# A change to a kernel

A Trainium2 kernel in raw Bass. Each change is traced through the code before it is run; then its result is given, and at the end why.

## The inputs

From the reference program:

~~~python
kernel_name = 'mk_seq_postln_d2_jaxref_r8_2be78f'
~~~

The reference program's inputs, by name, type and shape:

~~~text
L0_attn_x: float32 [1, 1024, 512]
L0_attn_A_log: float32 [512, 16]
L0_attn_D: float32 [512]
L0_attn_x_proj_w: float32 [48, 512]
L0_attn_dt_proj_w: float32 [512, 16]
L0_attn_dt_proj_b: float32 [512]
L0_ffn_W_gate: float16 [1792, 512]
L0_ffn_W_up: float16 [1792, 512]
L0_ffn_W_down: float16 [512, 1792]
L1_attn_wq: float32 [512, 512]
L1_attn_wk: float32 [512, 512]
L1_attn_wv: float32 [512, 512]
L1_attn_wo: float32 [512, 512]
L1_ffn_gate_qweight: int32 [64, 1376]
L1_ffn_gate_scales: float16 [4, 1376]
L1_ffn_gate_zeros: int32 [4, 172]
L1_ffn_up_qweight: int32 [64, 1376]
L1_ffn_up_scales: float16 [4, 1376]
L1_ffn_up_zeros: int32 [4, 172]
L1_ffn_down_qweight: int32 [172, 512]
L1_ffn_down_scales: float16 [11, 512]
L1_ffn_down_zeros: int32 [11, 64]
~~~

## The kernel

This version passes the check below. Parts that the changes do not touch are left out, as marked.

~~~python
import concourse.bass as bass
from concourse import mybir
from contextlib import ExitStack
import itertools
P = 128
T = 1024
TT = T // P
D = 512
DC = D // P
NS = 16
DTR = 16
F0 = 1792
# ... lines 13 to 16 left out
NH = 32
HD = D // NH
NP = NH // 2
GH = 4
NG = NH // GH
HALF = 512
# ... lines 23 to 31 left out
class Tally:
    def __init__(self, eng, sem):
        self.eng, self.sem, self.at = eng, sem, 0
    def done(self, ins):
        ins.then_inc(self.sem, 1)
        self.at = self.at + 1
        self.eng.wait_ge(self.sem, self.at)
    def loop(self, i, per):
        self.base = self.at
        self.at = self.base + i * per
    def end(self, passes, per):
        self.at = self.base + passes * per
def build(nc, x_fm, a_log, d_skip, xw, dtw, wg0, wu0, wd0, wq, wk, wv, wo,
# ... lines 45 to 49 left out
    ds = bass.ds
    ctx = ExitStack()
    with ctx:
# ... lines 53 to 57 left out
        def small(name, shape, dt=f32):
            return ctx.enter_context(nc.sbuf_tensor(name, shape, dt))
        def sem(name):
            return ctx.enter_context(nc.semaphore(name))
        ps = ctx.enter_context(nc.psum_tensor("ps", [P, 8, HALF], f32))
        def banks(a, n):
            return ps[:, a:a + n, :].rearrange("p b n -> p (b n)")
# ... lines 65 to 80 left out
        wd0_sb = view(186, M0 * D, f16).rearrange("p (m d) -> p m d", m=M0)
        xtok = view(16, TT * D, f32).rearrange("p (i d) -> p i d", i=TT)
# ... lines 83 to 88 left out
        wraw = view(0, 2 * DC * D, f32).rearrange("p (b c d) -> p b c d", b=2, c=DC)
        wsp = view(120, 4 * 2 * DC * D, f16).rearrange("p (w s c d) -> p w s c d", w=4, s=2, c=DC)
        ident_sb = small("ident_sb", [P, P])
        ident64 = small("ident64", [P, SUB], f16)
        b_tok = small("b_tok", [P, TT, NS], f16)
        c_dram = nc.dram_tensor("c_rows", [NS, T], f32, kind="Internal").ap()
        alog_sb = small("alog_sb", [P, DC, NS])
        negA = small("negA", [P, DC, NS])
        dskip_sb = small("dskip_sb", [P, DC])
        series_sb = small("series_sb", [P, 1])
        square_sb = small("square_sb", [P, 1])
        xw_sb = small("xw_sb", [P, DC, 2 * NS + DTR])
        dtw_sb = small("dtw_sb", [2 * NS + DTR + 1, D])
        xn = view(152, 2 * D, f32).rearrange("p (b d) -> p b d", b=2)
        st6 = small("st6", [P, 6])
        mv = small("mv", [P, 2, 2])
        eps_sb = small("eps_sb", [P, 1])
        sdev = small("sdev", [P, 2])
        rstd = small("rstd", [P, 2])
        shift = small("shift", [P, 2])
        tok_stack = view(0, 2 * NH * 64, f16).rearrange("p (w h d) -> p w h d", w=2, h=NH)
        rot_a = view(188, 2 * D, f32).rearrange("p (w h d) -> p w h d", w=2, h=NH)
        rot_b = view(192, 2 * D, f32).rearrange("p (w h d) -> p w h d", w=2, h=NH)
        q_st = view(48, NP * T, f16).rearrange("p (r t) -> p r t", r=NP)
        k_st = view(80, NP * T, f16).rearrange("p (r t) -> p r t", r=NP)
        v_tok = view(156, TT * D, f32).rearrange("p (i d) -> p i d", i=TT)
# ... lines 115 to 118 left out
        o_tok = view(32, TT * D, f32).rearrange("p (i d) -> p i d", i=TT)
# ... lines 120 to 128 left out
        cos_sb = small("cos_sb", [P, TT, HD])
        sin_sb = small("sin_sb", [P, TT, HD])
        mask_sb = view(156, 2 * P, f32).rearrange("p (s n) -> p s n", s=2)
        picks_sb = view(157, 2 * P, f32).rearrange("p (s n) -> p s n", s=2)
        mask_b = small("mask_b", [P, 2, P], bf16)
        picks_b = small("picks_b", [P, 2, P], bf16)
        b_parts = [x[:].rearrange("p s n -> p (s n)").bitcast(f32).rearrange("p (q n) -> p q n", q=TT) for x in (mask_b, picks_b)]
        ident_h = small("ident_h", [P, P], f16)
        skips = small("skips", [P, DC, SUB])
# ... lines 138 to 177 left out
        def exp_units(half, j):
            lo, hi = query_cols(half, j)
            return [(0, 1)] if 2 * (hi - lo) <= HALF else [(0,), (1,)]
# ... lines 181 to 185 left out
        START = {'s': 36, 'k': 0, 't': 1, 'o': -1, 'v': -2, 'n': 1}
        def attention_order():
            of_group = {
# ... lines 189 to 192 left out
                "t": [("turn", half) for half in range(2)],
                "o": [("out", half) for half in range(2)]}
            order = []
            for period in range(-2, NG + 2):
                taken = dict.fromkeys(of_group, 0)
                for letter in PATTERN:
                    steps = of_group[letter]
                    g, at = divmod(period * len(steps) + START[letter] + taken[letter], len(steps))
                    taken[letter] += 1
                    kind, half, *rest = steps[at]
# ... lines 203 to 206 left out
                        order.append(("keep", g, half))
            return order
        ORDER = attention_order()
        IN_RING = [step for step in ORDER if step[0] in ("search", "turn", "out")]
        RING_AT = {step: EARLY + n for n, step in enumerate(IN_RING)}
        def ring_bank(n):
            return n % 2 if n < EARLY else (n - EARLY) % RING
        NB = 2 * DC + DC
        w_words = [view(kb, NB * P, i32) for kb in (156, 162)]
        w_scales = [view(kb, NB * P, f16) for kb in (168, 171)]
        w_zeros = [view(kb, NB * P // PACK, i32) for kb in (180, 181)]
        w_nib = view(182, NB * P, i32)
        w_full = view(80, NB * P, f32)
        z_nib = view(196, NB * P // 2, f16).bitcast(u8)
        o_half = view(198, D, f16)
        gu = [view(kb, 2 * 2 * DC * P, f16).rearrange("p (s b n) -> p s b n", s=2, b=2 * DC) for kb in (56, 60)]
        wd1 = view(124, 2 * M1 * D, f16).rearrange("p (s m d) -> p s m d", s=2, m=M1)
        h1h = view(102, M1 * T, f16).rearrange("p (m t) -> p m t", m=M1)
        h1l = view(32, M1 * T, f16).rearrange("p (m t) -> p m t", m=M1)
        sg1 = view(0, 2 * T, f32).rearrange("p (b t) -> p b t", b=2)
        h132 = view(8, 2 * T, f32).rearrange("p (b t) -> p b t", b=2)
        shift_sb = small("shift_sb", [P, 1], i32)
        ld_shift = sem("ld_shift")
        ld_w1 = [sem("ld_w1_0"), sem("ld_w1_1")]
        w1_nib, w1_full, w1_scaled, w1_high, w1_low = (
# ... lines 232 to 237 stand in the diff
        warm_set = sem("warm_set")
        ld_wraw = [sem(f"ld_wraw{w}") for w in range(4)]
        consts_made = sem("consts_made")
        xp_done, dtin_done, negA_done = sem("xp_done"), sem("dtin_done"), sem("negA_done")
        dtl_done, z_abs, softlog, dt_done = sem("dtl_done"), sem("z_abs"), sem("softlog"), sem("dt_done")
        c_stored = sem("c_stored")
        def part_of(rows, k):
            return rows.rearrange("p (r k t) -> p k r t", r=2, k=2)[:, k]
        def whole(c):
            return c + 2
        c_loaded = [sem(f"c_loaded{n}") for n in range(NS)]
        b_kept, b_turned, b_high, diag_built, ident64_made = (
            sem("b_kept"), sem("b_turned"), sem("b_high"), sem("diag_built"), sem("ident64_made"))
        b_low, b_copied = sem("b_low"), sem("b_copied")
        diag_by_act, diag_by_pool = sem("diag_by_act"), sem("diag_by_pool")
        ACT_PIECES = {2: (6, 0), 3: (6, 1), 4: (8, 0), 5: (8, 1), 8: (11, 0), 9: (11, 1), 10: (14, 0), 11: (14, 1)}
        POOL_PIECES = {1: (7, 0), 3: (7, 1), 5: (12, 0), 7: (12, 1), 9: (15, 0), 11: (15, 1)}
        BUILT = {0: (2,), 1: (4,), 2: (5,), 4: (9,), 5: (10,), 6: (13,)}
        BY_DVE = [0, 1] + [n for later in BUILT.values() for n in later]
        BY_ACT = [n for n, e in ACT_PIECES.values() if e]
        BY_POOL = [3] + [n for n, e in POOL_PIECES.values() if e]
        skips_made, y_last = sem("skips_made"), sem("y_last")
        z_pos, dtx_done, dtx_turned, tok_high_done, tok_low_done = (
            sem("z_pos"), sem("dtx_done"), sem("dtx_turned"), sem("tok_high_done"), sem("tok_low_done"))
        dA_done, dbx_done, scan_done, hc_done = sem("dA_done"), sem("dbx_done"), sem("scan_done"), sem("hc_done")
        y_added, y_taken = sem("y_added"), sem("y_taken")
        POOL_SUMS = DC * NS - 2
        def squares(c):
            return dt_[:, c % 2, :] if c == 1 else banks(DT_BANK[c], 2)
        x_kept = sem("x_kept")
        ln_in, ln_taken, var_done, sdev_done, x_normed = sem("ln_in"), sem("ln_taken"), sem("var_done"), sem("sdev_done"), sem("x_normed")
# ... lines 269 to 279 left out
        dve_own, act_own = sem("dve_own"), sem("act_own")
        block = ctx.enter_context(nc.Block())
        @block.sync
        def _(sp):
# ... lines 284 to 286 left out
            for dst, src in ((dtw_sb[2 * NS:, :], dtw), (ident_sb[:], ident), (dskip_sb[:], d_skip),
                             (alog_sb[:], a_log.rearrange("(c p) n -> p c n", p=P))):
                sp.dma_start(dst, src).then_inc(ld_small, 16)
# ... lines 290 to 303 left out
            sp.wait_ge(ln_in, TT)
            for w, src in enumerate((wq, wk, wv, wo)):
                if w >= 2:
                    sp.wait_ge(w_low, w - 1)
                sp.dma_start(wraw[:, w % 2], src.rearrange("(c p) d -> p c d", p=P)).then_inc(ld_wraw[w], 16)
            for dst, src in ((cos_sb[:], cos.rearrange("(i p) d -> p i d", p=P)),
                             (sin_sb[:], sin.rearrange("(i p) d -> p i d", p=P))):
                sp.dma_start(dst, src).then_inc(ld_tab, 16)
# ... lines 312 to 315 left out
            def put_rows(g, half):
                sp.wait_ge(ring_read, RING_AT["turn", g, half] + 1)
# ... lines 318 to 320 left out
            def load_words(m, slot):
                sp.dma_start(w_words[slot][:], w1_q[ds(m, 1)].rearrange("m r n -> (m r) n")).then_inc(ld_w1[slot], 16)
                sp.dma_start(w_zeros[slot][:], w1_z[ds(m, 1), :].broadcast_to([P, NB * P // PACK])).then_inc(ld_w1[slot], 16)
            def load_scales(m, slot):
                sp.dma_start(w_scales[slot][:], w1_s[ds(m, 1), :].broadcast_to([P, NB * P])).then_inc(ld_w1[slot], 16)
# ... lines 326 to 338 left out
            with sp.Fori(1, M1 // 2) as k:
# ... lines 340 to 346 left out
            for t in range(TT):
                sp.wait_ge(x_normed, 3 * TT + t + 1)
# ... lines 349 to 352 left out
        def _(pe):
            pe.wait_ge(warm_set, 1)
            for _ in range(9):
                nc.tensor.matmul(banks(0, 1), warm[:, 0:P], warm[:], start=True, stop=True)
# ... lines 357 to 371 left out
            def dt_linear(c, halves=(0, 1)):
                for h in halves:
                    last = nc.tensor.matmul(banks(DT_BANK[c] + h, 1), dtw_sb[2 * NS:, c * P:(c + 1) * P],
# ... lines 375 to 443 left out
                        residual(c)
                    if n == LAG + 1 and c:
                        pe.wait_ge(y_taken, c)
                        residual(c)
                    for lag in SUM_LAGS[c > 0].get(n, (LAG,)):
                        if i >= lag:
                            add_y(i - lag)
            for n in range(NS - LAG, NS):
                add_y((DC - 1) * NS + n)
            def norm_stage(ln, make, turn=True, straight=False, between=None):
                def produce(t, u, first):
                    if not first:
                        pe.wait_ge(ln_taken if ln else x_normed, TT * max(ln - 1, 0) + t + 1 - len(LN_BANKS[ln]))
                    make(t, LN_BANKS[ln][t % 4] if ln == 0 else u).then_inc(ln_in, 1)
                def turn_tile(t, u, first):
                    pe.wait_ge(x_normed, TT * ln + t + 1)
                    if not first:
                        pe.wait_ge(xl_done, TT * ln + t - 1)
                    for c in range(DC):
                        last = nc.tensor.transpose(ps[:, 2 + u, c * P:(c + 1) * P], xn[:, u, c * P:(c + 1) * P], ident_sb[:])
                    last.then_inc(x_turned, 1)
                produce(0, 0, True)
                produce(1, 1, True)
                for t in range(2, TT if straight else 4):
                    produce(t, t % 2, ln == 0 and t < 4)
# ... lines 469 to 479 stand in the diff
                    turn_tile(TT - 2, 0, False)
                    turn_tile(TT - 1, 1, False)
            def turn_residual(t, u):
                for c in range(DC):
                    last = nc.tensor.transpose(ps[:, u, c * P:(c + 1) * P], xT[:, c, t * P:(t + 1) * P], ident_sb[:])
                return last
            def project(w, src_h, src_l, t, bank, signal):
                for c in range(DC):
                    for part, s in ((src_h, 0), (src_l, 0), (src_h, 1)):
                        last = nc.tensor.matmul(banks(bank, 1), part[:, c, ds(t * P, P)], wsp[:, w, s, c, :],
                                                start=(c == 0 and part is src_h and s == 0), stop=(c == DC - 1 and s == 1))
                return last.then_inc(signal, 1) if signal is not None else last
            def first_projections():
                pe.wait_ge(xl_done, TT + 1)
                pe.wait_ge(w_low, 4)
                project(0, xh, xl, 0, qkv_bank(0, 0), q_proj)
                project(1, xh, xl, 0, qkv_bank(0, 1), k_proj)
            def gate_up0(n, lo=0, hi=HALF):
                h, m = divmod(n, M0)
                gate, up = unit_banks(unit0_slot(n))
                before = unit0_before(n)
                for w, bank, free, signal in ((wg0_sb, gate, silu_done, gate_done), (wu0_sb, up, h_done, up_done)):
                    if before is not None:
                        pe.wait_ge(free, before + 1)
                    for c in range(DC):
                        for part in (xh, xl):
                            last = nc.tensor.matmul(banks(bank, 1)[:, lo:hi], w[:, c, m * P:(m + 1) * P], part[:, c, h * HALF + lo:h * HALF + hi],
                                                    start=(c == 0 and part is xh), stop=(c == DC - 1 and part is xl))
                    if hi == HALF:
                        last.then_inc(signal, 1)
            def turn_first(t):
                if t >= 4:
                    pe.wait_ge(x_normed, (1, 2, 5, 6)[t - 4])
                pe.wait_ge(y_taken, DC + t // 4)
                pe.wait_ge(y_last, 1 + t // 4)
                turn_residual(t, LN_BANKS[0][t]).then_inc(ln_in, 1)
            def turn_normed(t):
                pe.wait_ge(x_normed, t + 1)
# ... lines 518 to 548 left out
            def down0(t, u):
                for m in range(M0):
# ... lines 551 to 556 left out
                    for part in (hh, hl):
                        last = nc.tensor.matmul(banks(u, 1), part[:, m, ds(t * P, P)], wd0_sb[:, m, :],
# ... lines 559 to 563 left out
            turned = banks(6, 2).bitcast(f16)
# ... lines 565 to 578 left out
            def search(g, half, k, n):
                i, key, w, heads = SEARCH[half][k]
                bank = ring_slot(n)
                for at, (r, b) in enumerate(heads):
                    rows = slice(64 * b, 64 * b + 64)
                    dst = ps[:, bank, at * w:at * w + w]
# ... lines 585 to 621 left out
            def keys(g, half, j, pairs, e):
# ... lines 623 to 626 left out
                lo, hi = query_cols(half, j)
                for at, r in enumerate(pairs):
                    for b in range(2):
                        rows = slice(64 * b, 64 * b + 64)
                        last = nc.tensor.matmul(ps[:, 3 + 2 * (e % 2) + b, at * (hi - lo):(at + 1) * (hi - lo)],
                                                k_st[rows, 2 * g + r, j * P:(j + 1) * P], q_st[rows, 2 * g + r, lo:hi], start=True, stop=True)
                last.then_inc(st_full, 1)
            def values(g, half, j):
# ... lines 635 to 642 left out
                lo, hi = query_cols(half, j)
                for a in range(GH):
                    last = nc.tensor.matmul(ps[32 * a:32 * a + 32, 7, lo - HALF * half:HALF], v_ring[g % 2][:, j, a, :],
                                            p_t[n % 4][:, a, 0:hi - lo], start=(j == 0), stop=(j == 4 * half + 3))
                last.then_inc(pv_step, 1)
            def turn_out(g, half, n):
                pe.wait_ge(o_kept, 2 * g + half + 1)
                bank = ring_slot(n)
                for b in range(4):
                    i = 4 * half + b
                    last = nc.tensor.transpose(ps[:, bank, b * P:(b + 1) * P], o_raw[:, i * P:(i + 1) * P], ident_sb[:])
# ... lines 654 to 658 left out
            for kind, g, half, *at in ORDER:
                if kind == "keys":
                    keys(g, half, *at, e)
                    e += 1
                elif kind == "values":
                    values(g, half, *at)
                elif kind == "search":
                    search(g, half, *at, RING_AT[kind, g, half, *at])
                elif kind == "turn":
# ... lines 668 to 677 left out
            def second_out(t):
                pe.wait_ge(ol_done, t + 1 if t < 2 else TT)
                if t >= 4:
                    pe.wait_ge(ln_taken, TT + t - 3)
                project(3, oh, ol, t, LN_BANKS[2][t % 4], None).then_inc(ln_in, 1)
            def second_turn(t):
                pe.wait_ge(x_normed, 2 * TT + t + 1)
# ... lines 685 to 689 left out
            def gate_up1(m, u, halves=(0, 1), first=False, only=(0, 1), chunks=tuple(range(DC))):
                for w, bank, free, signal in ((0, 4 - 4 * u, silu1_done, gate1_done), (1, 6 - 4 * u, h1_done, up1_done)):
# ... lines 692 to 695 left out
                    for c in chunks:
                        for s, part in ((0, x3h), (0, x3l), (1, x3h)):
                            for h in halves:
                                last = nc.tensor.matmul(banks(bank + h, 1), gu[u][:, s, w * DC + c, :],
                                                        part[:, c, h * HALF:(h + 1) * HALF],
                                                        start=(c == 0 and s == 0 and part is x3h), stop=(c == DC - 1 and s == 1))
                    if halves != (0,):
                        last.then_inc(signal, 1)
            for t in range(4):
                second_out(t)
            for t in range(4):
                second_turn(t)
                second_out(t + 4)
            second_turn(4)
            pe.wait_ge(w1_low, 1)
            pe.wait_ge(xl_done, 2 * TT + TT // 2)
            gate_up1(0, 0, (0,), first=True, only=(0,))
            second_turn(5)
            second_turn(6)
            pe.wait_ge(ln_taken, TT + 7)
            gate_up1(0, 0, (0,), first=True, only=(1,), chunks=(0, 1))
            second_turn(7)
            gate_up1(0, 0, (0,), first=True, only=(1,), chunks=(2, 3))
            pe.wait_ge(xl_done, 3 * TT)
            gate_up1(0, 0, (1,), first=True)
            for m in range(1, 3):
                pe.wait_ge(w1_low, m + 1)
                gate_up1(m, m % 2, first=(m == 1))
            with pe.Fori(1, M1 // 2) as k:
# ... lines 725 to 736 stand in the diff
            pe.wait_ge(h1l_done, M1 - 1)
            norm_stage(3, down1, turn=False)
        @block.scalar
        def _(act):
            own = Tally(act, act_own)
            nc.scalar.preload_act_table_set("natural_log_exp_and_others")
            act.wait_ge(consts_made, 4)
            def keep_dt_in(k):
                act.wait_ge(xp_done, k + 1)
                nc.scalar.copy(part_of(dt_in[2 * NS:2 * NS + DTR, :], k),
                               ps[2 * NS:2 * NS + DTR, 6 + k, :].rearrange("p (r t) -> p r t", r=2)).then_inc(dtin_done, 1)
            def soft_first(k, part):
                e, d, small, log = (part_of(x, k) for x in (e_[:], dt_[:, 0, :], small_e[:], log_e[:]))
                if part == 0:
                    act.wait_ge(dtl_done, k + 1)
                    nc.scalar.activation(e, ps[:, DT_BANK[0] + k, :].rearrange("p (r t) -> p r t", r=2), ACT.Abs).then_inc(z_abs, 1)
                    act.wait_ge(z_abs, k + 1)
                    own.done(nc.scalar.activation(e, e, ACT.Exp, scale=-1.0))
                elif part == 1:
                    nc.scalar.activation(d, e, ACT.Square, bias=square_sb[:], scale=3.0 ** -0.5).then_inc(softlog, 1)
                else:
                    nc.scalar.activation(small, e, ACT.Relu, bias=series_sb[:], scale=-1.0).then_inc(softlog, 1)
                    nc.scalar.activation(log, e, ACT.Ln, bias=1.0).then_inc(softlog, 1)
            def soft_log(c, part):
                if part == 0:
                    act.wait_ge(dtl_done, whole(c))
                    act.wait_ge(dt_done, whole(c - 1))
                    nc.scalar.activation(e_[:], banks(DT_BANK[c], 2), ACT.Abs).then_inc(z_abs, 1)
                    act.wait_ge(z_abs, whole(c))
                    own.done(nc.scalar.activation(e_[:], e_[:], ACT.Exp, scale=-1.0))
                elif part == 1:
                    if c > 1:
                        act.wait_ge(z_pos, c)
                    nc.scalar.activation(squares(c), e_[:], ACT.Square, bias=square_sb[:], scale=3.0 ** -0.5).then_inc(softlog, 1)
                elif part == 4:
                    nc.scalar.activation(small_e[:], e_[:], ACT.Relu, bias=series_sb[:], scale=-1.0).then_inc(softlog, 1)
                elif part == 2:
                    nc.scalar.activation(log_e[:], e_[:], ACT.Ln, bias=1.0).then_inc(softlog, 1)
                else:
                    act.wait_ge(dtx_turned, whole(c - 1))
                    nc.scalar.activation(dtx[:], banks(DT_BANK[c], 2), ACT.Relu).then_inc(z_pos, 1)
            def tok_high(c):
                act.wait_ge(dtx_turned, whole(c))
                nc.scalar.copy(dtx_tok[c % 2][:, 0].rearrange("p q d -> p (q d)"), banks(TURN_BANK[c], 2)).then_inc(tok_high_done, 1)
# ... lines 781 to 786 left out
            def tok_high_first(k):
                act.wait_ge(dtx_turned, k + 1)
                nc.scalar.copy(dtx_tok[0][:, 0, 4 * k:4 * k + 4, :].rearrange("p q d -> p (q d)"), banks(TURN_BANK[0] + k, 1)).then_inc(tok_high_done, 1)
            keep_dt_in(0)
            act.wait_ge(ld_small, 4 * 16)
            own.done(nc.scalar.activation(negA[:], alog_sb[:], ACT.Exp))
# ... lines 793 to 802 left out
            for c in range(DC):
                act.wait_ge(dt_done, whole(c))
                def step(n):
# ... lines 806 to 808 left out
                    nc.scalar.activation(dA[i % 3][:], dt_[:, c % 2, :], ACT.Exp, scale=negA[:, c, n:n + 1]).then_inc(dA_done, 1)
                def diag_piece(n, e):
                    if n == BY_ACT[0] and e == 0:
                        act.wait_ge(b_copied, 2)
                    for q in range(TT):
                        last = nc.scalar.activation(diag[n][:, e, q, :], ident64[:], ACT.Identity, scale=b_parts[e][:, q, n:n + 1])
# ... lines 815 to 836 left out
            def norm_stage(ln, turn=True):
                def high(t, u):
                    act.wait_ge(x_turned, TT * ln + t + 1)
                    nc.scalar.copy(XH[ln][:, :, ds(t * P, P)], ps[:, 2 + u, :].rearrange("p (c t) -> p c t", c=DC)).then_inc(xh_done, 1)
                def root(t, u):
                    act.wait_ge(var_done, TT * ln + t + 1)
                    nc.scalar.activation(sdev[:, u:u + 1], mv[:, u, 1:2], ACT.Sqrt, bias=eps_sb[:]).then_inc(sdev_done, 1)
                root(0, 0)
                root(1, 1)
                with act.Fori(0, TT // 2 - 1) as k:
                    for u in range(2):
                        if turn:
                            high(2 * k + u, u)
                        root(2 * k + u + 2, u)
                if turn:
# ... lines 852 to 854 left out
            def first_root(t):
                act.wait_ge(var_done, t + 1)
                nc.scalar.activation(sdev[:, t % 2:t % 2 + 1], mv[:, t % 2, 1:2], ACT.Sqrt, bias=eps_sb[:]).then_inc(sdev_done, 1)
            def first_normalise(t):
                u = t % 2
                act.wait_ge(shift_made, t + 1)
                if t >= 2:
                    act.wait_ge(x_kept, t - 1)
                    act.wait_ge(x_turned, t - 1)
                nc.scalar.activation(xn[:, u, :], banks(LN_BANKS[0][t], 1), ACT.Identity, bias=shift[:, u:u + 1],
                                     scale=rstd[:, u:u + 1]).then_inc(x_normed, 1)
# ... lines 866 to 871 left out
            def gate_taken(n):
# ... lines 873 to 875 left out
                nc.scalar.activation(sg[:, n % 4, :], banks(unit_banks(unit0_slot(n))[0], 1), ACT.Silu).then_inc(silu_done, 1)
# ... lines 877 to 912 left out
            def keep_queries(t):
                act.wait_ge(q_turned, t + 1)
                nc.scalar.copy(q_st[:, :, ds(t * P, P)], banks(6, 2).bitcast(f16).rearrange("p (r t) -> p r t", r=NP)).then_inc(q_kept, 1)
            def stack(t, first):
# ... lines 917 to 924 left out
                nc.scalar.mul(v_tok[:, t, :], banks(qkv_bank(t, 2), 1), 1.0 / WS).then_inc(v_kept, 1)
# ... lines 926 to 931 left out
            def keep_out(g, half):
# ... lines 933 to 935 left out
                nc.scalar.copy(o_raw[:, half * HALF:(half + 1) * HALF], banks(7, 1)).then_inc(o_kept, 1)
            def exponentials(g, half, j, pairs, e):
# ... lines 938 to 941 left out
                lo, hi = query_cols(half, j)
                bank, w = 3 + 2 * (e % 2), hi - lo
                if len(pairs) == 1:
                    dst, src = p_t[n % 4][:, 2 * pairs[0]:2 * pairs[0] + 2, 0:w], ps[:, bank:bank + 2, 0:w]
                else:
                    dst = p_t[n % 4][:, :, 0:w].rearrange("p (r b) w -> p b r w", r=2)
                    src = ps[:, bank:bank + 2, 0:2 * w].rearrange("p b (r w) -> p b r w", r=2)
                nc.scalar.activation(dst, src, ACT.Exp, scale=float(HD) ** -0.5).then_inc(exp_done, 1)
            e = 0
            for kind, g, half, *at in ORDER:
                if kind == "keys":
                    exponentials(g, half, *at, e)
# ... lines 954 to 962 left out
            def weights_high(m, u, first=False):
# ... lines 964 to 967 left out
                nc.scalar.mul(wd1[:, 0, m, :], w_full[:, 2 * DC * P:], WS).then_inc(w1_high, 1)
            weights_high(1, 1, True)
            def second_root(t):
                act.wait_ge(var_done, 2 * TT + t + 1)
                nc.scalar.activation(sdev[:, t % 2:t % 2 + 1], mv[:, t % 2, 1:2], ACT.Sqrt, bias=eps_sb[:]).then_inc(sdev_done, 1)
            def second_normalise(t):
                u = t % 2
                act.wait_ge(shift_made, TT + t + 1)
                act.wait_ge(x_kept, 2 * TT + t - 1)
                if t >= 2:
                    act.wait_ge(x_turned, 2 * TT + t - 1)
                nc.scalar.activation(xn[:, u, :], xtok[:, t, :], ACT.Identity, bias=shift[:, u:u + 1],
                                     scale=rstd[:, u:u + 1]).then_inc(x_normed, 1)
# ... lines 981 to 995 left out
            def ffn1(m, u, first):
# ... lines 997 to 999 left out
                nc.scalar.activation(sg1[:, u, :], banks(4 - 4 * u, 2), ACT.Silu, scale=1.0 / WS).then_inc(silu1_done, 1)
# ... lines 1001 to 1005 left out
            with act.Fori(1, M1 // 2) as k:
# ... lines 1007 to 1010 left out
            norm_stage(3, turn=False)
        @block.gpsimd
        def _(pool):
            def diag_piece(n, e):
                mask64 = ident64[:].unsqueeze(1).broadcast_to([P, TT, SUB])
                ins = nc.gpsimd.tensor_tensor(diag[n][:, e], mask64, b_parts[e][:, :, n:n + 1].broadcast_to([P, TT, SUB]), ALU.mult)
# ... lines 1017 to 1021 left out
            for c in range(DC):
                for n in range(NS):
# ... lines 1024 to 1031 left out
                    nc.gpsimd.tensor_tensor(hC[i % 4][:], hst[i % 3][:], c_all[:, n, :], ALU.mult).then_inc(hc_done, 1)
                    if c == 0 and n in POOL_PIECES:
                        diag_piece(*POOL_PIECES[n])
            def keep(ln):
                with pool.Fori(0, TT // 2) as k:
                    for u in range(2):
                        pool.wait_ge(x_normed, TT * ln + 2 * k + u + 1)
                        nc.gpsimd.tensor_copy(xtok[:, 2 * k + u, :], xn[:, u, :]).then_inc(x_kept, 1)
# ... lines 1040 to 1049 left out
            def stack(t):
                for w in range(2):
                    pool.wait_ge(roped, 2 * t + w + 1)
                    nc.gpsimd.tensor_tensor(rot_a[:, w], rot_a[:, w], rot_b[:, w], ALU.add).then_inc(rope_summed, 1)
                for w in range(2):
                    pool.wait_ge(stack_high, 2 * t + w + 1)
                    at = 16 if w == 0 else 32
                    nc.gpsimd.tensor_tensor(tok_stack[:, w, :, at:at + HD], rot_a[:, w], tok_stack[:, w, :, 0:HD],
                                            ALU.subtract).then_inc(stack_low, 1)
            with pool.Fori(0, TT) as t:
# ... lines 1060 to 1076 left out
            for g in range(NG):
                for j in range(TT):
# ... lines 1079 to 1081 left out
                    if j == 3 and g == NG - 1:
                        pool.wait_ge(w1_full, 1)
                        nc.gpsimd.tensor_tensor(w_full[:], w_full[:], w_scales[0][:], ALU.mult).then_inc(w1_scaled, 1)
            pool.wait_ge(w1_full, 2)
            nc.gpsimd.tensor_tensor(w_full[:], w_full[:], w_scales[1][:], ALU.mult).then_inc(w1_scaled, 1)
            keep(2)
            with pool.Fori(1, M1 // 2) as k:
                for u in range(2):
                    pool.wait_ge(w1_full, 2 * k + u + 1)
                    nc.gpsimd.tensor_tensor(w_full[:], w_full[:], w_scales[u][:], ALU.mult).then_inc(w1_scaled, 1)
            pool.wait_ge(w1_full, M1)
            nc.gpsimd.tensor_tensor(w_full[:], w_full[:], w_scales[0][:], ALU.mult).then_inc(w1_scaled, 1)
        @block.vector
        def _(dve):
            own = Tally(dve, dve_own)
# ... lines 1097 to 1102 left out
            nc.vector.tensor_tensor(ident64[:], ident_sb[:, 0:SUB], ident_sb[:, SUB:P], ALU.add).then_inc(ident64_made, 1)
            nc.vector.tensor_scalar(dskip_sb[:], dskip_sb[:], 1.0, None, ALU.add).then_inc(consts_made, 1)
            dve.wait_ge(ident64_made, 1)
            dve.wait_ge(consts_made, 5)
            for c in range(DC):
                nc.vector.tensor_scalar(skips[:, c, :], ident64[:], dskip_sb[:, c:c + 1], None, ALU.mult).then_inc(skips_made, 1)
# ... lines 1109 to 1112 left out
            def first_dt(k, part):
                e, d, small, log = (part_of(x, k) for x in (e_[:], dt_[:, 0, :], small_e[:], log_e[:]))
                if part == 0:
                    dve.wait_ge(softlog, 3 * k + 1)
                    own.done(nc.vector.scalar_tensor_tensor(d, d, 13.0 / 16, e, ALU.add, ALU.mult))
                elif part == 1:
                    dve.wait_ge(softlog, 3 * k + 3)
                    own.done(nc.vector.copy_predicated(log, small.bitcast(mybir.dt.uint16), d))
                elif part == 2:
                    nc.vector.scalar_tensor_tensor(d, ps[:, DT_BANK[0] + k, :].rearrange("p (r t) -> p r t", r=2), 0.0, log,
                                                   ALU.max, ALU.add).then_inc(dt_done, 1)
                else:
                    dve.wait_ge(dt_done, k + 1)
                    at = lambda x: x.rearrange("p (r q t) -> p r q t", r=2, q=TT)[:, :, 4 * k:4 * k + 4, :]
                    nc.vector.tensor_tensor(dtx[:, k * HALF:(k + 1) * HALF].rearrange("p (q r t) -> p r q t", q=TT // 2, r=2),
                                            at(dt_[:, 0, :]), at(xT[:, 0, :]), ALU.mult).then_inc(dtx_done, 1)
# ... lines 1129 to 1137 left out
            def build_diag(n):
                mask64 = ident64[:].unsqueeze(1).broadcast_to([P, TT, SUB])
                nc.vector.tensor_tensor(diag[n][:, 0], mask64, b_all[:, :, n:n + 1].broadcast_to([P, TT, SUB]), ALU.mult)
                nc.vector.tensor_tensor(diag[n][:, 1], mask64, b_rest[:, :, n:n + 1].broadcast_to([P, TT, SUB]),
                                        ALU.mult).then_inc(diag_built, 1)
            def make_dt(c, part):
                d = dt_[:, c % 2, :]
                if part == 0:
                    dve.wait_ge(softlog, 3 * whole(c) - 2)
                    own.done(nc.vector.scalar_tensor_tensor(d, squares(c), 13.0 / 16, e_[:], ALU.add, ALU.mult))
                elif part == 1:
                    dve.wait_ge(softlog, 3 * whole(c))
                    own.done(nc.vector.copy_predicated(log_e[:], small_e[:].bitcast(mybir.dt.uint16), d))
                elif part == 2:
                    dve.wait_ge(z_pos, c)
                    nc.vector.tensor_tensor(d, dtx[:], log_e[:], ALU.add).then_inc(dt_done, 1)
                else:
                    dve.wait_ge(dt_done, whole(c))
                    nc.vector.tensor_tensor(dtx[:].rearrange("p (q r t) -> p r q t", q=TT, r=2), d.rearrange("p (r q t) -> p r q t", q=TT, r=2),
                                            xT[:, c, :].rearrange("p (r q t) -> p r q t", q=TT, r=2), ALU.mult).then_inc(dtx_done, 1)
            def scan(n, c):
# ... lines 1159 to 1163 left out
                nc.vector.tensor_tensor_scan(hst[i % 3][:], dA[i % 3][:], banks(2 * (i % 2), 2), 0.0, ALU.mult, ALU.add).then_inc(scan_done, 1)
            def take_last():
                dve.wait_ge(y_added, NS * DC)
                for h in range(2):
                    nc.vector.tensor_copy(xT[SUB:P, DC - 1, h * HALF:(h + 1) * HALF], ps[SUB * h:SUB * h + SUB, 7, :]).then_inc(y_last, 1)
            def last_products():
                for i in range(POOL_SUMS, DC * NS):
# ... lines 1171 to 1175 left out
                    nc.vector.tensor_tensor(hC[i % 4][:], hst[i % 3][:], c_all[:, n, :], ALU.mult).then_inc(hc_done, 1)
            def tok_low(c):
                dve.wait_ge(tok_high_done, whole(c))
                rest, high = (dtx_tok[c % 2][:, s].rearrange("p q d -> p (q d)") for s in (1, 0))
                nc.vector.tensor_tensor(rest, banks(TURN_BANK[c], 2), high, ALU.subtract).then_inc(tok_low_done, 1)
            def first_low(k):
                dve.wait_ge(tok_high_done, k + 1)
                rest, high = (dtx_tok[0][:, s, 4 * k:4 * k + 4, :].rearrange("p q d -> p (q d)") for s in (1, 0))
                nc.vector.tensor_tensor(rest, banks(TURN_BANK[0] + k, 1), high, ALU.subtract).then_inc(tok_low_done, 1)
# ... lines 1185 to 1206 left out
            take_last()
            def norm_stage(ln, scale, turn=True):
                def bank(t):
                    return banks(LN_BANKS[ln][t % len(LN_BANKS[ln])], 1)
                def take(t):
                    dve.wait_ge(ln_in, TT * ln + t + 1)
                    if scale is None:
                        return
                    dve.wait_ge(x_kept, TT * (ln - 1) + t + 1)
                    src = xtok[:, t, :]
                    if ln == 3:
                        nc.vector.tensor_scalar(o_half[:], bank(t), scale, None, ALU.mult).then_inc(ln_taken, 1)
                        dve.wait_ge(ln_taken, TT * (ln - 1) + t + 1)
                        own.done(nc.vector.tensor_tensor(src, src, o_half[:], ALU.add))
                    else:
                        nc.vector.scalar_tensor_tensor(src, bank(t), scale, src, ALU.mult, ALU.add).then_inc(ln_taken, 1)
                        dve.wait_ge(ln_taken, TT * (ln - 1) + t + 1)
                def stats(t):
                    return nc.vector.bn_stats(st6[:], bank(t) if scale is None else xtok[:, t, :])
                def variance(t, u):
                    nc.vector.bn_aggr(mv[:, u, :], st6[:]).then_inc(var_done, 1)
                    dve.wait_ge(var_done, TT * ln + t + 1)
                def root_taken(t, u):
                    dve.wait_ge(sdev_done, TT * ln + t + 1)
                    own.done(nc.vector.reciprocal(rstd[:, 0:1], sdev[:, u:u + 1]))
                def normalise(t, u):
                    if ln == 3 and t >= 2:
                        dve.wait_ge(out_stored[u], 16 * (t // 2))
                    elif ln or t >= 2:
                        dve.wait_ge(x_kept, TT * ln + t - 1)
                        if turn or t < 2:
                            dve.wait_ge(x_turned, TT * ln + t - 1)
                    src = bank(t) if scale is None else xtok[:, t, :]
                    nc.vector.tensor_scalar(xn[:, u, :], src, mv[:, u, 0:1], rstd[:, 0:1], ALU.subtract, ALU.mult).then_inc(x_normed, 1)
                def low(t, u):
                    dve.wait_ge(xh_done, TT * ln + t + 1)
                    nc.vector.tensor_tensor(XL[ln][:, :, ds(t * P, P)], ps[:, 2 + u, :].rearrange("p (c t) -> p c t", c=DC),
                                            XH[ln][:, :, ds(t * P, P)], ALU.subtract).then_inc(xl_done, 1)
# ... lines 1245 to 1251 stand in the diff
                        own.done(stats(t + 1))
                    if t:
                        dve.wait_ge(x_normed, TT * ln + t)
                    root_taken(t, u)
                    if more:
                        variance(t + 1, 1 - u)
                    normalise(t, u)
                    if turn and t:
# ... lines 1260 to 1265 stand in the diff
                own.done(nc.vector.bn_stats(st6[:], banks(LN_BANKS[0][t], 1)))
                if t >= 2:
                    dve.wait_ge(sdev_done, t - 1)
                nc.vector.bn_aggr(mv[:, t % 2, :], st6[:]).then_inc(var_done, 1)
                dve.wait_ge(var_done, t + 1)
            def first_shift(t):
                u = t % 2
                dve.wait_ge(sdev_done, t + 1)
                if t >= 2:
                    dve.wait_ge(x_normed, t - 1)
                own.done(nc.vector.reciprocal(rstd[:, u:u + 1], sdev[:, u:u + 1]))
                nc.vector.scalar_tensor_tensor(shift[:, u:u + 1], mv[:, u, 0:1], -1.0, rstd[:, u:u + 1], ALU.mult, ALU.mult).then_inc(shift_made, 1)
            def first_rest(t):
                dve.wait_ge(xh_done, t + 1)
                nc.vector.tensor_tensor(xl[:, :, t * P:(t + 1) * P], ps[:, 2 + t % 2, :].rearrange("p (c t) -> p c t", c=DC),
                                        xh[:, :, t * P:(t + 1) * P], ALU.subtract).then_inc(xl_done, 1)
            def product(n):
                dve.wait_ge(silu_done, n + 1)
                dve.wait_ge(up_done, n + 1)
                if n >= 4:
                    dve.wait_ge(hl_done, n - 3)
                nc.vector.tensor_tensor(h32[:, n % 4, :], sg[:, n % 4, :], banks(unit_banks(unit0_slot(n))[1], 1), ALU.mult).then_inc(h_done, 1)
            def product_rest(n):
                h, m = divmod(n, M0)
                dve.wait_ge(hh_done, n + 1)
                at = slice(h * HALF, (h + 1) * HALF)
                nc.vector.tensor_tensor(hl[:, m, at], h32[:, n % 4, :], hh[:, m, at], ALU.subtract).then_inc(hl_done, 1)
            def weight_low(w):
                dve.wait_ge(w_high, w + 1)
                nc.vector.scalar_tensor_tensor(wsp[:, w, 1], wraw[:, w % 2], WS, wsp[:, w, 0], ALU.mult, ALU.subtract).then_inc(w_low, 1)
# ... lines 1296 to 1323 left out
            def rope(w, t):
# ... lines 1325 to 1327 left out
                src = banks(qkv_bank(t, w), 1).rearrange("p (h d) -> p h d", h=NH)
                h2 = HD // 2
                tab = lambda x, a, b: x[:, t, a:b].unsqueeze(1).broadcast_to([P, NH, b - a])
                nc.vector.tensor_tensor(rot_a[:, w], src, tab(cos_sb, 0, HD), ALU.mult)
                nc.vector.tensor_tensor(rot_b[:, w, :, 0:h2], src[:, :, h2:HD], tab(sin_sb, 0, h2), ALU.mult)
                nc.vector.tensor_tensor(rot_b[:, w, :, h2:HD], src[:, :, 0:h2], tab(sin_sb, h2, HD), ALU.mult).then_inc(roped, 1)
            def keep_keys(t):
                dve.wait_ge(k_turned, t + 1)
                nc.vector.tensor_copy(k_st[:, :, ds(t * P, P)], banks(6, 2).bitcast(f16).rearrange("p (r t) -> p r t", r=NP)).then_inc(k_kept, 1)
# ... lines 1337 to 1360 left out
            def divide(g, half, n):
                dve.wait_ge(ring_full, n + 1)
                src = ps[:, ring_bank(n), :].rearrange("p (i a d) -> p i a d", i=4, a=GH)
                nc.vector.reciprocal(r_den[:].unsqueeze(3), src[:, :, :, HD:HD + 1]).then_inc(r_made, 1)
                dve.wait_ge(r_made, 2 * g + half + 1)
                nc.vector.tensor_tensor(o_tok[:, 4 * half:4 * half + 4, g * GH * HD:(g + 1) * GH * HD].rearrange("p i (a d) -> p i a d", a=GH),
                                        src[:, :, :, 0:HD], r_den[:].unsqueeze(3).broadcast_to([P, 4, GH, HD]),
                                        ALU.mult).then_inc(ring_read, 1)
# ... lines 1369 to 1380 left out
            def first_weights_high():
                dve.wait_ge(w1_scaled, 1)
                nc.vector.tensor_scalar(gu[0][:, 0], w_full[:, 0:2 * DC * P].rearrange("p (b n) -> p b n", n=P), WS, None, ALU.mult).then_inc(w1_high, 1)
                nc.vector.tensor_scalar(wd1[:, 0, 0, :], w_full[:, 2 * DC * P:], WS, None, ALU.mult).then_inc(w1_high, 1)
            def weights_low(m, u):
                dve.wait_ge(w1_high, 2 * m + 2)
                nc.vector.scalar_tensor_tensor(gu[u][:, 1].rearrange("p b n -> p (b n)"), w_full[:, 0:2 * DC * P], WS,
                                               gu[u][:, 0].rearrange("p b n -> p (b n)"), ALU.mult, ALU.subtract)
                nc.vector.scalar_tensor_tensor(wd1[:, 1, m, :], w_full[:, 2 * DC * P:], WS, wd1[:, 0, m, :],
                                               ALU.mult, ALU.subtract).then_inc(w1_low, 1)
                dve.wait_ge(w1_low, m + 1)
            for kind, g, half, *at in ORDER:
                if kind == "search":
                    maxima(half, *at, RING_AT[kind, g, half, *at])
                elif kind == "negate":
                    negate(g, half)
                elif kind == "turn":
# ... lines 1398 to 1416 left out
            def second_stats(t):
                src = xtok[:, t, :]
                dve.wait_ge(ln_in, 2 * TT + t + 1)
                dve.wait_ge(x_kept, TT + t + 1)
                nc.vector.scalar_tensor_tensor(src, banks(LN_BANKS[2][t % 4], 1), 1.0 / WS, src, ALU.mult, ALU.add).then_inc(ln_taken, 1)
                dve.wait_ge(ln_taken, TT + t + 1)
                own.done(nc.vector.bn_stats(st6[:], src))
                nc.vector.bn_aggr(mv[:, t % 2, :], st6[:]).then_inc(var_done, 1)
                dve.wait_ge(var_done, 2 * TT + t + 1)
            def second_shift(t):
                u = t % 2
                dve.wait_ge(sdev_done, 2 * TT + t + 1)
                dve.wait_ge(x_normed, 2 * TT + t - 1)
                own.done(nc.vector.reciprocal(rstd[:, u:u + 1], sdev[:, u:u + 1]))
                nc.vector.scalar_tensor_tensor(shift[:, u:u + 1], mv[:, u, 0:1], -1.0, rstd[:, u:u + 1], ALU.mult, ALU.mult).then_inc(shift_made, 1)
# ... lines 1432 to 1448 left out
            def ffn1(m, u, first):
# ... lines 1450 to 1453 left out
                nc.vector.scalar_tensor_tensor(h132[:, u, :], banks(6 - 4 * u, 2), 1.0 / WS, sg1[:, u, :], ALU.mult, ALU.mult).then_inc(h1_done, 1)
# ... lines 1455 to 1464 left out
            with dve.Fori(1, M1 // 2 - 1) as k:
# ... lines 1466 to 1477 left out
            norm_stage(3, 1.0 / WS, turn=False)
def kernel(**inputs):
# ... lines 1480 to 1491 left out
    def tiles(kind, rows):
        per = P if kind != "zeros" else P // PACK
        at = np.zeros((M1, rows, 3 * DC, per), get["L1_ffn_gate_" + kind].dtype)
        for i, name in enumerate(("gate", "up")):
            a = get[f"L1_ffn_{name}_{kind}"].reshape(DC, rows, -1)
            for m in range(M1):
                part = a[:, :, m * per:(m + 1) * per]
                at[m, :, i * DC:(i + 1) * DC, :part.shape[2]] = part.transpose(1, 0, 2)
        a = get["L1_ffn_down_" + kind]
        for m in range(M1):
            part = a[m * rows:(m + 1) * rows]
            at[m, :part.shape[0], 2 * DC:] = part.reshape(part.shape[0], DC, per)
        return at.reshape(M1, rows, -1)
# ... lines 1505 to 1521 left out
    args.append(nc.dram_tensor("out_0_dram", (1, T, D), mybir.dt.float32, kind="ExternalOutput").ap())
# ... lines 1523 to 1525 left out
~~~

## The check

Each version is built for the chip and then run in the instruction-level simulator with its race detector on. The run must end, and the outputs must be finite and agree with the reference within bounds. A version can fail by a data race, a semaphore race, a deadlock, NaN or inf, wrong values, a read of memory that it has not written, or a refusal by the build. The simulator fills memory that was never written with NaN and refuses most reads of bytes that still belong to an earlier tile. The race detector takes semaphore waits and drains, with what follows from them, as order. Queue order serves between TensorE's matmuls and transposes, except in the row-tile case below; on another engine it does not order a compute instruction's write after an earlier compute instruction's read, whatever the distance. It also counts as data races, when nothing orders them, two engines on one PSUM bank and 32-partition quadrant, reads included; two matmuls from different row tiles of one tiling mode into one bank and quadrant; and two Pool instructions in which different Q7 cores both read or both write the same 16 partitions, the cores being counted from each operand's start partition. A wait on an engine's compute instruction covers its earlier compute instructions. Most reads of SBUF or PSUM bytes last written under another tensor's name are refused, padding included.

## Change 1, to the kernel above

~~~diff
--- before.py
+++ after.py
@@ -232,6 +232,7 @@
             sem("w1_nib"), sem("w1_full"), sem("w1_scaled"), sem("w1_high"), sem("w1_low"))
         gate1_done, up1_done, silu1_done, h1_done, h1h_done, h1l_done = (
             sem("gate1_done"), sem("up1_done"), sem("silu1_done"), sem("h1_done"), sem("h1h_done"), sem("h1l_done"))
+        last_half, st12 = sem("last_half"), small("st12", [P, 12])
         out_stored = [sem("out_stored0"), sem("out_stored1")]
         ld_xw, ld_small, ld_w0 = sem("ld_xw"), sem("ld_small"), sem("ld_w0")
         ld_x = [[sem(f"ld_x{k}_{c}") for c in range(DC)] for k in range(2)]
@@ -469,11 +470,16 @@
                     if turn:
                         turn_tile(t - 2, t % 2, t < 4)
                 if not straight:
-                    with pe.Fori(2, TT // 2) as k:
+                    with pe.Fori(2, TT // 2 if turn else TT // 2 - 1) as k:
                         for u in range(2):
                             produce(2 * k + u, u, False)
                             if turn:
                                 turn_tile(2 * k + u - 2, u, False)
+                    if not turn:
+                        produce(TT - 2, 0, False)
+                        pe.wait_ge(ln_taken, TT * (ln - 1) + TT - 2)
+                        make(TT - 1, 1, 0, D // 2).then_inc(last_half, 1)
+                        make(TT - 1, 1, D // 2, D).then_inc(ln_in, 1)
                 if between is not None:
                     between()
                 if turn:
@@ -725,12 +731,12 @@
                 for v in range(2):
                     pe.wait_ge(w1_low, 2 * k + 2 + v)
                     gate_up1(2 * k + 1 + v, 1 - v)
-            def down1(t, u):
+            def down1(t, u, lo=0, hi=D):
                 for m in range(M1):
                     if isinstance(t, int) and t == 0 and m == M1 - 1:
                         pe.wait_ge(h1l_done, M1)
                     for part, s in ((h1h, 0), (h1l, 0), (h1h, 1)):
-                        last = nc.tensor.matmul(banks(u, 1), part[:, m, ds(t * P, P)], wd1[:, s, m, :],
+                        last = nc.tensor.matmul(banks(u, 1)[:, lo:hi], part[:, m, ds(t * P, P)], wd1[:, s, m, lo:hi],
                                                 start=(m == 0 and part is h1h and s == 0), stop=(m == M1 - 1 and s == 1))
                 return last
             pe.wait_ge(silu1_done, M1)
@@ -1245,7 +1251,14 @@
                 take(0)
                 own.done(stats(0))
                 variance(0, 0)
-                for t in range(TT):
+                def take_last(lo, hi):
+                    dve.wait_ge(x_kept, TT * ln)
+                    src = xtok[:, TT - 1, lo:hi]
+                    own.done(nc.vector.tensor_scalar(o_half[:, lo:hi], bank(TT - 1)[:, lo:hi], scale, None, ALU.mult))
+                    own.done(nc.vector.tensor_tensor(src, src, o_half[:, lo:hi], ALU.add))
+                    at = 6 * lo // (hi - lo)
+                    own.done(nc.vector.bn_stats(st12[:, at:at + 6], src))
+                for t in range(TT if turn else TT - 2):
                     u, more = t % 2, t + 1 < TT
                     if more:
                         take(t + 1)
@@ -1260,6 +1273,19 @@
                         low(t - 1, 1 - u)
                     if t + 1 == TT and turn:
                         low(TT - 1, 1)
+                if not turn:
+                    dve.wait_ge(x_normed, TT * ln + TT - 2)
+                    root_taken(TT - 2, 0)
+                    normalise(TT - 2, 0)
+                    dve.wait_ge(last_half, 1)
+                    take_last(0, D // 2)
+                    dve.wait_ge(ln_in, TT * ln + TT)
+                    take_last(D // 2, D)
+                    nc.vector.bn_aggr(mv[:, 1, :], st12[:]).then_inc(var_done, 1)
+                    dve.wait_ge(var_done, TT * ln + TT)
+                    dve.wait_ge(x_normed, TT * ln + TT - 1)
+                    root_taken(TT - 1, 1)
+                    normalise(TT - 1, 1)
             XH, XL = {0: xh, 1: xh}, {0: xl, 1: xl}
             def first_stats(t):
                 dve.wait_ge(ln_in, t + 1)
~~~

### Trace

**Step 1. The hunks.**
- Hunk 1 adds semaphore `last_half` and SBUF tensor `st12` [P, 12], 48 bytes per partition in f32.
- Hunk 2 (TensorE `norm_stage`): for `turn=False` the loop becomes `Fori(2, 3)`. Then come `produce(TT - 2, 0, False)`, a wait on `ln_taken`, and two calls `make(TT - 1, 1, ...)` for columns 0:256 and 256:512. The first increments `last_half`, the second `ln_in`.
- Hunk 3 (`down1`) takes `lo, hi` and slices the PSUM output and the `wd1` columns.
- Hunk 4 (VectorE) adds a local `take_last(lo, hi)` and shortens the loop to `range(TT - 2)` for `turn=False`.
- Hunk 5 (VectorE) adds the tail for tiles 6 and 7, using `o_half`, `st12`, `mv[:, 1, :]`, `rstd`, `xn` and bank(7).

**Step 2. New names and space.** `st12` is written by `bn_stats` at `at = 6 * lo // (hi - lo)`: 6*0//256 = 0 and 6*256//256 = 6. So columns 0:6 and 6:12 are both written before `bn_aggr(mv[:, 1, :], st12[:])`, each behind `own.done`. Both groups cover 256 elements, so the aggregate matches one statistic over 512. The growth of 48 bytes is small and the total cannot be formed from the printed lines. The inner `take_last` is local to `norm_stage`; the outer `take_last()` is called before that definition and keeps its own body.

**Step 3. TensorE counts, ln = 3.** `produce(0, 0, True)` and `produce(1, 1, True)` are unchanged. The static range gives t = 2 and 3, `Fori(2, 3)` gives k = 2 with t = 4 and 5, and then t = 6 comes from the new call. The definition of `LN_BANKS[3]` is not printed. `make` gets `u` as its bank for ln = 3, so the banks written are 0 and 1, and a two-entry list fits. Then `produce(6, 0)` waits for `ln_taken` ≥ 16 + 7 - 2 = 21, which is tile 4 taken from bank 0. For tile 7, `pe.wait_ge(ln_taken, TT * (ln - 1) + TT - 2)` is 22, which is tile 5 taken. Its increment sits on `tensor_scalar(o_half[:], bank(t), ...)`, the only reader of the bank in that stage. Bank 1 is therefore free for the first half of tile 7.

**Step 4. VectorE counts and deadlock.** The loop runs t = 0..5. At t = 0 it takes tile 1, at t = 3 tile 4, and at t = 5 tile 6 with `dve.wait_ge(ln_in, 31)`. TensorE reaches 31 at `produce(6, ...)`, which needs 21, and that was given by `take(4)`. `ln_taken` ends at 23; tile 7 no longer increments it, and the printed TensorE wait asks only for 22. At t = 5 the body also runs `variance(6, 0)` and `normalise(5, 1)`, so `x_normed` becomes 30. The tail waits for 30, then normalises tile 6, giving 31. `last_half` reaches 1 and `ln_in` reaches 32 without help from the tail. ScalarE's `root(7, 1)` waits for `var_done` ≥ 32, given by the tail's `bn_aggr`. `root_taken(7, 1)` waits for `sdev_done` ≥ 32. No cycle appears.

**Step 5. SBUF hazards of the tail.** Is `o_half` overwritten too soon? `take(6)` ends with `own.done(... tensor_tensor(src, src, o_half[:], ALU.add))`, so that read has completed. `mv[:, 1, :]` was last read by `normalise(5, 1)`, covered by the wait on `x_normed` for 30, and by ScalarE's root(5), covered by `sdev_done` ≥ 30 inside `root_taken(5, 1)`. `rstd[:, 0:1]` for tile 7 is rewritten after `x_normed` ≥ 31, which covers normalise(6). `xn[:, 1]` for tile 7 waits on `out_stored[1]` ≥ 16 * 3, the store of tile 5. These all hold.

**Step 6. Flags in the split matmul.** The second `make` begins with `start=True` on columns 256:512 of bank 1. By the Trainium skill's PSUM page that clears bits over the whole 2 KiB bank but leaves data alone. The first group has already finished its last matmul, and no later matmul accumulates into columns 0:256. The values in the first half survive. The `wd1[:, s, m, lo:hi]` slice pairs with `banks(u, 1)[:, lo:hi]`, both 256 wide, so the arithmetic is right.

**Step 7. Who else touches bank 1 during the second half?** After `make(TT - 1, 1, 0, D // 2).then_inc(last_half, 1)` TensorE proceeds straight to `make(TT - 1, 1, D // 2, D).then_inc(ln_in, 1)`. `down1` has no wait for t = 7, because its only wait is for t == 0. Meanwhile VectorE passes `dve.wait_ge(last_half, 1)` and runs `take_last(0, D // 2)`, whose first operation reads `bank(TT - 1)[:, 0:256]`. The result is correct only if that names the bank written, so it is bank 1.

Is this read ordered against the second group's writes? Its only predecessors on TensorE are those up to the `last_half` increment. The wait `ln_in` ≥ 32 comes after `take_last(0, D // 2)`, not before. In the other direction, TensorE waits on nothing that VectorE signals after the read. So a VectorE read of bank 1, partitions 0 to 127, and TensorE writes to bank 1, partitions 0 to 127, are unordered.

**Step 8. Do disjoint columns excuse it?** Columns 0:256 and 256:512 share no byte. The PSUM page of the Trainium skill says the hazard is per bank and 32-partition quadrant, not per address, and that disjoint columns of one bank still raised the collision. Both halves lie in one 2 KiB bank: 512 f32 columns are exactly that bank. All four quadrants are common, since `down1` writes 128 token rows and the VectorE read covers P partitions. The check counts this pair as a data race.

**Step 9. Remaining place.** The second `take_last(D // 2, D)` follows `ln_in` ≥ 32, which covers every matmul of tile 7, so it is ordered. The fault lies only in the first call.

**Step 10. Weighing.** Counts, statistics, bits and SBUF reuse all close. What stays open is the half-bank overlap: `last_half` releases a VectorE read of bank 1 while TensorE's second group for the same bank follows at once, with no edge either way. It rests on missing order, so it does not depend on a lucky schedule. The forecast is a data race by PSUM bank conflict.

Verdict before the run: it fails with a data race (chance of passing: 4 in 100).

### Result

The version failed with a data race.

~~~text
PsumBankConflict: PSUM bank conflict (core 0): DVE READ(ps) and the earlier PE WRITE(ps) both use PSUM bank 1, partitions 0-31, and nothing orders them: the earlier instruction is PE instruction #7504 and engine DVE is only synchronized with PE instructions through #7481.
Prior Instruction I-8928 :  PE Matmult out=[dt.float32@ps_set+768:[[4096, 128], [1, 256]]] in=[dt.float16@arena_set+67328:[[102400, 128], [1, 256]], dt.float16@arena_set+24448:[[102400, 128], [1, 128]]] start_tensor_calc=False stop_tensor_calc=False tile_size=(128, 128) tile_position=(0, 0) 
Current Instruction I-12892 : DVE TensorScalarPtr wait:S[x_kept]>=24 out=[dt.float16@arena_set+101376:[[102400, 128], [1, 256]]] in=[dt.float32@ps_set+512:[[4096, 128], [1, 256]], 0.00390625] op0=AluOpType.mult reverse0=False op1=AluOpType.bypass reverse1=False apply_transpose=False is_tensor_scalar_addr=False is_scalar_tensor_tensor=False is_tensor_tensor_scan=False negate_second_output=False  update:S[dve_own]++1
~~~

## Trying a fix

Steps 7 and 8 found this. DVE's `TensorScalarPtr` reads bank 1 from `ps_set+512`, synchronized through PE #7481. PE #7504 writes columns from `ps_set+768` in that bank. The repair tried here separates the halves by bank: waiting for the second group would lose the overlap.

~~~diff
--- before.py
+++ after.py
@@ -480,5 +480,5 @@
                         pe.wait_ge(ln_taken, TT * (ln - 1) + TT - 2)
                         make(TT - 1, 1, 0, D // 2).then_inc(last_half, 1)
-                        make(TT - 1, 1, D // 2, D).then_inc(ln_in, 1)
+                        make(TT - 1, 2, D // 2, D).then_inc(ln_in, 1)
                 if between is not None:
                     between()
@@ -1255,5 +1255,5 @@
                     dve.wait_ge(x_kept, TT * ln)
                     src = xtok[:, TT - 1, lo:hi]
-                    own.done(nc.vector.tensor_scalar(o_half[:, lo:hi], bank(TT - 1)[:, lo:hi], scale, None, ALU.mult))
+                    own.done(nc.vector.tensor_scalar(o_half[:, lo:hi], banks(1 + 2 * lo // D, 1)[:, lo:hi], scale, None, ALU.mult))
                     own.done(nc.vector.tensor_tensor(src, src, o_half[:, lo:hi], ALU.add))
                     at = 6 * lo // (hi - lo)
~~~

The first read stays in bank 1 while the second group fills bank 2, whose read still waits for `ln_in` at 32. `1 + 2 * lo // D` gives 1 and 2. Bank 2 last held an `up` result of `gate_up1` with `u` = 1; the waits on `h1l_done` likely cover its reader. The new risk is the left-out waits and calls of that reader, or a fault in the tail hidden so far; both look small, and no tensor grows. Chance of passing: 90 in 100.

The patched version passed the check.

The run confirms that the halves in banks 1 and 2 no longer conflict and that the check finds no further fault; the patched version was not run on a chip. The patch cures the fault: it adds no wait and keeps the overlap of the first read with the second group. What it gives up is bank 2, idle in this tail. The forecast's "likely" on bank 2's reader rested on left-out lines.

## Why change 1 failed

The deciding rule, in the check and in the Trainium skill's PSUM page, is bank and 32-partition quadrant, not bytes. The page measured collisions at disjoint columns, with wrong data for readers, so on a chip the read could return wrong data whenever the two overlap (not run). The kernel before the change had one group per tile and read it only after its `ln_in`.

The trace in hindsight. Step 7 decided it by finding no edge between the first `take_last` and the second group; step 8 supplied the bank rule. Both hold. Recounted: 21 and 22 for `ln_taken`, its end at 23, `ln_in` 31 and 32, `x_normed` 30 and 31, 16 * 3 for `out_stored[1]`, and offsets 0 and 6 in `st12`. Step 3 inferred a two-entry `LN_BANKS[3]`, whose definition is left out, and step 7 took bank 1 from the need for a correct result; the message confirms bank 1 for tile 7 on both sides. The trace named no second fault, and none showed. The deadlock, statistics and flag questions it closed fit the patched version, which keeps those lines apart from the bank.

To carry over. When one PSUM tile is split into column groups so that another engine can start early, check whether the early read and the later matmuls share a bank and quadrant with nothing to order them; disjoint columns do not separate them.
